# A change to a kernel

A Trainium2 kernel in raw Bass. Each change is traced through the code before it is run; then its result is given, and at the end why.

## The inputs

From the reference program:

~~~python
kernel_name = 'mk_decoder_preln_d4_seqx_r8_21dc7b'
~~~

The reference program's inputs, by name, type and shape:

~~~text
x: float32 [2, 512, 128]
ctx_768: float32 [2, 77, 96]
mask_BxS2_bf1: bool [2, 77]
mask_BxS2_bk0: bool [2, 77]
L0_attn_c_attn_kernel: float32 [384, 128]
L0_attn_c_attn_bias: float32 [384]
L0_attn_c_proj_kernel: float32 [128, 128]
L0_attn_c_proj_bias: float32 [128]
L0_xattn_g_norm: float32 [128]
L0_xattn_null_kv: float32 [2, 64]
L0_xattn_Wq: float32 [128, 1024]
L0_xattn_Wkv: float32 [96, 2048]
L0_xattn_Wout: float32 [1024, 128]
L0_xattn_g_out: float32 [128]
L0_ffn_Wr: float32 [128, 8]
L0_ffn_br: float32 [8]
L0_ffn_W1: float32 [8, 128, 512]
L0_ffn_b1: float32 [8, 512]
L0_ffn_W2: float32 [8, 512, 128]
L0_ffn_b2: float32 [8, 128]
L1_attn_Wq: float32 [128, 16, 64]
L1_attn_Wkv_down: float32 [128, 32]
L1_attn_Wk_up: float32 [32, 16, 64]
L1_attn_Wv_up: float32 [32, 16, 64]
L1_attn_Wout: float32 [16, 64, 128]
L1_xattn_ln_x_g: float32 [96]
L1_xattn_ln_x_b: float32 [96]
L1_xattn_ln_l_g: float32 [128]
L1_xattn_ln_l_b: float32 [128]
L1_xattn_qn_g: float32 [64]
L1_xattn_kn_g: float32 [64]
L1_xattn_Wq: float32 [128, 128]
L1_xattn_Wkv: float32 [256, 96]
L1_xattn_Wlkv: float32 [256, 128]
L1_xattn_Wo: float32 [128, 128]
L1_xattn_bo: float32 [128]
L1_ffn_w_gate: int32 [384, 128]
L1_ffn_w_up: int32 [384, 128]
L1_ffn_w_down: int32 [128, 384]
L2_attn_w_qkv: float32 [384, 128]
L2_attn_w_proj: float32 [128, 128]
L2_attn_b_proj: float32 [128]
L2_xattn_Wq: float32 [128, 128]
L2_xattn_bq: float32 [128]
L2_xattn_Wk: float32 [96, 128]
L2_xattn_bk: float32 [128]
L2_xattn_Wv: float32 [96, 128]
L2_xattn_bv: float32 [128]
L2_xattn_Wo: float32 [128, 128]
L2_xattn_bo: float32 [128]
L2_ffn_norm_weight: float32 [128]
L2_ffn_router_weight: float32 [16, 128]
L2_ffn_router_bias: float32 [16]
L2_ffn_fc1_weight: float32 [16, 512, 128]
L2_ffn_fc1_bias: float32 [16, 512]
L2_ffn_fc2_weight: float32 [16, 128, 512]
L2_ffn_fc2_bias: float32 [16, 128]
L3_attn_conv_w: float32 [128, 4]
L3_attn_Wq: float32 [128, 64]
L3_attn_Wkg: float32 [128, 64]
L3_attn_Wv: float32 [128, 128]
L3_attn_Wg: float32 [128, 128]
L3_attn_bg: float32 [128]
L3_attn_Wout: float32 [128, 128]
L3_attn_aug_balance: float32 [64]
L3_xattn_w_q: float32 [128, 128]
L3_xattn_b_q: float32 [128]
L3_xattn_w_k: float32 [96, 128]
L3_xattn_b_k: float32 [128]
L3_xattn_w_v: float32 [96, 128]
L3_xattn_b_v: float32 [128]
L3_xattn_w_o: float32 [128, 128]
L3_xattn_b_o: float32 [128]
L3_ffn_Wq: float32 [16, 128, 64]
L3_ffn_Wk: float32 [16, 128, 64]
L3_ffn_Wv: float32 [16, 8, 128, 64]
L3_ffn_Wo: float32 [16, 8, 64, 128]
L3_ffn_Wsel_v: float32 [16, 8, 128]
L3_ffn_Wsel_o: float32 [16, 8, 128]
L3_ffn_ln1_g: float32 [128]
L3_ffn_ln1_b: float32 [128]
L3_ffn_ln2_g: float32 [128]
L3_ffn_ln2_b: float32 [128]
L3_ffn_W1: float32 [128, 512]
L3_ffn_b1: float32 [512]
L3_ffn_W2: float32 [512, 128]
L3_ffn_b2: float32 [128]
~~~

## The kernel

This version passes the check below. Parts that the changes do not touch are left out, as marked.

~~~python
from contextlib import ExitStack
import numpy as np
import concourse.bass as bass
import concourse.mybir as mybir
from concourse.alu_op_type import AluOpType as ALU
ACT = mybir.ActivationFunctionType
AX = mybir.AxisListType
F32 = mybir.dt.float32
BF16 = mybir.dt.bfloat16
I32 = mybir.dt.int32
U8 = mybir.dt.uint8
U32 = mybir.dt.uint32
P = 128
B, S = 2, 512
T = B * S
NT = T // P
NQ = S // P
SC, DC = 77, 96
H = 16
BIG = 3.0e38
LAG = 3
# ... lines 22 to 36 left out
        self.before_scores, self.after = before_scores or {}, after or {}
# ... lines 38 to 41 left out
def wait(eng, sem, value):
    if isinstance(value, int) and value <= 0:
        return
    eng.wait_ge(sem, value)
class Chain:
    def __init__(self, eng, sem):
        self.eng, self.sem, self.n = eng, sem, 0
    def done(self, instruction):
        instruction.then_inc(self.sem, 1)
        self.n = self.n + 1
        self.eng.wait_ge(self.sem, self.n)
def item(m, name, bank, times=1):
    m.items[name] = (bank, m.used[bank])
    m.used[bank] += times
def fill(m, pe, name, k=0):
    bank, base = m.items[name]
    wait(pe, m.emptied[bank], base + k)
    return m.ps[bank]
def filled(m, name):
    return m.filled[m.items[name][0]]
def read(m, eng, name, k=0):
    bank, base = m.items[name]
    eng.wait_ge(m.filled[bank], base + k + 1)
    return m.ps[bank]
def emptied(m, name):
    return m.emptied[m.items[name][0]]
def copied(m, eng, name, k=0):
    bank, base = m.items[name]
    eng.wait_ge(m.emptied[bank], base + k + 1)
# ... lines 71 to 74 left out
        last = nc.vector.bn_stats(m.stats[:, t, :], tile(t))
    m.dve.done(last)
    for t in tiles:
        last = nc.vector.bn_aggr(m.moments[:, t, :], m.stats[:, t, :])
    m.dve.done(last)
    half = slice(4 * j, 4 * j + 4)
# ... lines 81 to 100 left out
        last = nc.vector.scalar_tensor_tensor(m.xn[:, t, :], tile(t), m.moments[:, t, 0:1], gain, ALU.subtract, ALU.mult)
# ... lines 102 to 105 left out
        last = nc.vector.scalar_tensor_tensor(dst(t), m.xn[:, t, :], m.rstd[:, t:t + 1], added(t), ALU.mult, ALU.add)
# ... lines 107 to 109 left out
        half = slice(4 * j, 4 * j + 4)
# ... lines 111 to 113 left out
IDLE_BANK = 3
def keep_busy(nc, m, n, bank=IDLE_BANK):
    for _ in range(n):
        nc.tensor.matmul(m.ps[bank][:, 0:P], m.ident[:, :], m.ident[:, :], start=True, stop=True, skip_group_check=True)
def busy_through_norm(nc, pe, m, norm, first, second, third=4):
# ... lines 119 to 127 left out
        bank = fill(m, pe, f"{name}{j}")
# ... lines 129 to 133 left out
        bank = read(m, act, f"{name}{j}")
# ... lines 135 to 142 left out
def attend_tensor(nc, pe, m, a, before=None):
# ... lines 144 to 166 left out
        g, part = divmod(k - LAG, group_steps)
# ... lines 168 to 175 left out
def attend_vector(nc, dve, m, a, before=None):
# ... lines 177 to 193 left out
def attend_scalar(nc, act, m, a, before=None):
# ... lines 195 to 242 left out
        for bank in range(len(T_BANKS)):
# ... lines 244 to 249 left out
    bank, uses, _ = use
# ... lines 251 to 253 left out
    bank, _, count = use
# ... lines 255 to 266 left out
def quad_tensor(nc, pe, m, a, q, k, values, q_ready, v_ready, project):
    quad_scores(nc, pe, m, a, 0, (0, 1), q, k, q_ready)
    for i in range(SETS + 2):
# ... lines 270 to 284 left out
        if 0 <= n < SETS:
# ... lines 286 to 297 left out
            if a.ends_group(n):
                nc.tensor.matmul(m.ps[O_BANK][:, 0:P], m.zeros[:, :], m.ident[:, :], start=False, stop=True,
                                 skip_group_check=True).then_inc(filled(m, f"{a.name}o{group}"), 1)
# ... lines 301 to 311 left out
    bank = turn_filled(eng, m, a.turn[n, kt])
# ... lines 313 to 348 left out
        bank, uses, _ = a.share[group]
# ... lines 350 to 353 left out
def quad_vector(nc, dve, m, a, invert, before=None):
# ... lines 355 to 363 left out
        if before and i in before:
# ... lines 365 to 380 left out
def l0_attn_tensor(nc, pe, m):
# ... lines 382 to 403 left out
    own = lambda g: slice(32 * g, 32 * g + 32)
# ... lines 405 to 411 left out
def complete(nc, pe, m, name):
    for j in range(2):
        nc.tensor.matmul(m.ps[6 + j][:, 0:P], m.zeros[:, :], m.ident[:, :], start=False, stop=True,
                         skip_group_check=True).then_inc(filled(m, f"{name}{j}"), 1)
def tokens_tensor(nc, pe, m, name, x_t, w):
    for j in range(2):
        bank = fill(m, pe, f"{name}{j}")
# ... lines 419 to 430 left out
        bank = read(m, dve, f"{name}{j}")
        last = nc.vector.tensor_tensor(x[:, 4 * j:4 * j + 4, :], x[:, 4 * j:4 * j + 4, :],
                                       bank[:, :].rearrange("p (t d) -> p t d", d=P), ALU.add)
# ... lines 434 to 447 left out
        bank = read(m, act, f"l0ao{b}")
# ... lines 449 to 461 left out
        bank = read(m, dve, f"l0v{j}")
# ... lines 463 to 483 left out
def cross_tensor(nc, pe, m, a):
    nk, units = a.nk, cross_units()
    for k in range(XSTEPS + 3 + NQ):
        if k < XSTEPS:
            b, half, qt = units[k]
# ... lines 489 to 493 left out
        if 0 <= j < XSTEPS:
            b, half, qt = units[j]
# ... lines 496 to 502 left out
        if j >= 0:
            b, half, i = units[j]
# ... lines 505 to 534 left out
def cross_scalar(nc, act, m, a, units=cross_units()):
    nk = a.nk
    for k in range(XSTEPS + 2):
# ... lines 538 to 542 left out
        if j >= 0:
            b, half, qt = units[j]
# ... lines 545 to 567 left out
        bank = fill(m, pe, f"{name}{j}")
# ... lines 569 to 575 left out
        bank = fill(m, pe, f"{turn}{j}")
# ... lines 577 to 582 left out
        bank = read(m, act, f"{name}{j}")
# ... lines 584 to 587 left out
def l0_cross_tensor(nc, pe, m):
# ... lines 589 to 594 left out
        bank = fill(m, pe, f"l0xk{g}")
# ... lines 596 to 599 left out
        bank = fill(m, pe, f"l0xv{n}")
# ... lines 601 to 607 left out
        bank = fill(m, pe, f"l0xq{n}")
# ... lines 609 to 613 left out
    def scores(banks, b, half, qt):
        for e in range(2):
            nc.tensor.matmul(banks[e][:, 0:4 * nk], m.ones_bf[0:1, :], m.mask_row[0:1, b, :], start=True, stop=False,
                             skip_group_check=True)
        for i in range(4):
            g = 4 * half + i
            for e in range(2):
                rows = slice(64 * e, 64 * e + 64)
                last = nc.tensor.matmul(banks[e][:, i * nk:(i + 1) * nk], m.wide[rows, g, b * S + qt * P:b * S + (qt + 1) * P],
                                        m.keys_own[rows, b, g * nk:(g + 1) * nk], start=False, stop=i == 3,
                                        skip_group_check=True)
# ... lines 625 to 628 left out
        bank = fill(m, pe, name)
# ... lines 630 to 641 left out
def l0_cross_scalar(nc, act, m):
# ... lines 643 to 647 left out
        bank = read(m, act, f"l0xk{g}")
# ... lines 649 to 652 left out
        bank = read(m, act, f"l0xv{n}")
# ... lines 654 to 656 left out
        bank = read(m, act, f"l0xq{2 * g}")
# ... lines 658 to 660 left out
    def take_values(n):
        b, half, i = cross_units()[n]
        bank = read(m, act, f"l0xo{n}")
# ... lines 664 to 685 left out
        bank = read(m, dve, f"l0xq{2 * g + 1}")
# ... lines 687 to 701 left out
def over_tiles(row, tiles=NT):
    return row.rearrange("p (o d) -> p o d", o=1).broadcast_to([P, tiles, row.shape[1]])
# ... lines 704 to 738 left out
def l0_ffn_tensor(nc, pe, m):
# ... lines 740 to 745 left out
    bank = fill(m, pe, "l0fr")
    for t in range(NT):
        last = nc.tensor.matmul(bank[:, t * E0:(t + 1) * E0], m.xn_t[:, t * P:(t + 1) * P], w["wr"], start=True, stop=True)
# ... lines 749 to 756 left out
    def begin_output():
        for j in range(2):
            copied(m, pe, f"l0fg{j}")
        for j in range(2):
            bank = fill(m, pe, f"l0fy{j}")
            nc.tensor.matmul(bank[:, :], w["b2"][0:E0, :], m.gate_t[0:E0, j * S:(j + 1) * S], start=True, stop=False,
                             skip_group_check=True)
# ... lines 764 to 814 left out
def l0_ffn_vector(nc, dve, m):
# ... lines 816 to 820 left out
    bank = read(m, dve, "l0fr")
# ... lines 822 to 848 left out
    def one_pass(i):
        for k in range(16):
# ... lines 851 to 853 left out
            gate = m.wide[:, s, at] if isinstance(i, int) else m.wide[:, bass.ds(2 * i + s, 1), at].rearrange("p o n -> p (o n)")
# ... lines 855 to 864 left out
def l1_attn_tensor(nc, pe, m):
    w, a = m.w["l1a"], m.quad["l1a"]
    pe.wait_ge(m.loaded["l1a"], 16)
    bank = fill(m, pe, "l1aa0")
    for h in range(H):
        last = nc.tensor.matmul(bank[:, h * LATENT:(h + 1) * LATENT], w["wq"][0:64, h * P:(h + 1) * P],
                                w["wk_up"][0:64, h * LATENT:(h + 1) * LATENT], start=True, stop=True)
    last.then_inc(filled(m, "l1aa0"), 1)
    bank = fill(m, pe, "l1aw0")
    for h in range(H):
        r, g = divmod(h, GROUP)
        last = nc.tensor.matmul(bank[32 * g:32 * g + 32, r * P:(r + 1) * P], w["wv_up"][0:64, h * LATENT:(h + 1) * LATENT],
                                w["wo"][0:64, h * P:(h + 1) * P], start=True, stop=True, skip_group_check=True)
# ... lines 878 to 882 left out
        bank = fill(m, pe, f"l1al{j}")
        nc.tensor.matmul(bank[:, :], w["down"], m.xn_t[:, j * S:(j + 1) * S], start=True,
                         stop=True).then_inc(filled(m, f"l1al{j}"), 1)
    bank = fill(m, pe, "l1at0")
    for t in range(NT):
        last = nc.tensor.matmul(bank[:, t * LATENT:(t + 1) * LATENT], m.xn_t[:, t * P:(t + 1) * P], w["down"][:, 0:LATENT],
                                start=True, stop=True)
# ... lines 890 to 902 left out
    own = lambda g: slice(32 * g, 32 * g + 32)
# ... lines 904 to 914 left out
    bank = read(m, act, "l1aa0")
    nc.scalar.activation(m.lat_q, bank, ACT.Copy, scale=64 ** -0.5).then_inc(emptied(m, "l1aa0"), 1)
    bank = read(m, act, "l1aw0")
# ... lines 918 to 920 left out
        bank = read(m, act, f"l1al{j}")
        nc.scalar.activation(m.latent_t[:, j * S:(j + 1) * S], bank, ACT.Copy).then_inc(emptied(m, f"l1al{j}"), 1)
    bank = read(m, act, "l1aq0")
# ... lines 924 to 926 left out
        bank = read(m, act, f"l1ao{group}")
# ... lines 928 to 930 left out
        bank = turn_filled(act, m, a.ahead[group])
# ... lines 932 to 938 left out
    bank = read(m, dve, "l1at0")
# ... lines 940 to 960 left out
def l1_cross_tensor(nc, pe, m):
# ... lines 962 to 970 left out
    bank = fill(m, pe, "l1xc0")
    for b in range(B):
        last = nc.tensor.transpose(bank[0:DC, b * SC:(b + 1) * SC], m.context[:, b, :], m.ident[0:SC, 0:SC])
# ... lines 974 to 976 left out
        bank = fill(m, pe, f"l1xd{b}")
# ... lines 978 to 987 left out
    bank = fill(m, pe, "l1xct0")
    for b in range(B):
        last = nc.tensor.transpose(bank[:, b * SC:(b + 1) * SC], m.context_kv[0:SC, b, 0:P], m.ident[0:SC, 0:SC])
# ... lines 991 to 995 left out
    for k in range(XSTEPS + 3):
# ... lines 997 to 1016 left out
        if j >= 0 and (j + 1) % (2 * NQ) == 0:
# ... lines 1018 to 1021 left out
            for n in range(NQ + 1):
                for h in range(2):
# ... lines 1024 to 1027 left out
                    else:
                        last = nc.tensor.matmul(bank[hd, :], m.context_kv[0:SC, b, P + 64 * h:P + 64 * h + 64],
                                                m.tail_pt[0:SC, 2 * b + h, :], start=False, stop=True,
                                                skip_group_check=True)
            last.then_inc(filled(m, f"l1xo{b}"), 1)
    project_out_tensor(nc, pe, m, "l1xo", "l1xy", w["wo"])
def l1_cross_scalar(nc, act, m):
# ... lines 1035 to 1043 left out
    bank = read(m, act, "l1xc0")
    nc.scalar.activation(m.context_norm_t[0:DC, :], bank[0:DC, 0:B * SC], ACT.Copy).then_inc(emptied(m, "l1xc0"), 1)
    for b in range(B):
        bank = read(m, act, f"l1xd{b}")
# ... lines 1048 to 1051 left out
        bank = read(m, act, f"l1xqt{j}")
        nc.scalar.activation(m.q_t[:, j * S:(j + 1) * S], bank[:, :], ACT.Copy,
                             scale=w["qn_g"]).then_inc(emptied(m, f"l1xqt{j}"), 1)
    for j in range(2):
        bank = read(m, act, f"l1xkt{j}")
        for h in range(2):
            own = slice(64 * h, 64 * h + 64)
# ... lines 1059 to 1061 left out
    bank = read(m, act, "l1xct0")
    for h in range(2):
        own = slice(64 * h, 64 * h + 64)
        last = nc.scalar.activation(m.pair_k[own, 1, h, 0:B * SC], bank[own, 0:B * SC], ACT.Copy, scale=w["kn_g"][own, :])
# ... lines 1066 to 1091 left out
        last = nc.vector.bn_stats(m.stats[0:SC, b, :], m.context[:, b, :])
    d.done(last)
    for b in range(B):
        last = nc.vector.bn_aggr(m.moments[0:SC, b, :], m.stats[0:SC, b, :])
# ... lines 1096 to 1100 left out
        last = nc.vector.tensor_scalar(m.context[:, b, :], m.context[:, b, :], m.moments[0:SC, b, 0:1], m.rstd[0:SC, b:b + 1],
                                       ALU.subtract, ALU.mult)
# ... lines 1103 to 1159 left out
def l1_ffn_tensor(nc, pe, m):
# ... lines 1161 to 1165 left out
    part = lambda what, c: m.cast_w[:, what * F1 + c * P:what * F1 + (c + 1) * P]
    for k in range(2 * n + 1):
# ... lines 1168 to 1175 left out
        if q >= 0:
# ... lines 1177 to 1179 left out
            last = nc.tensor.matmul(bank, part(2, c), m.hidden[:, q % 4, :], start=c == 0, stop=c == n - 1,
                                    skip_group_check=True)
# ... lines 1182 to 1218 left out
        bank = fill(m, pe, f"l2ao{b}") if qt == 0 else m.ps[6 + b]
# ... lines 1220 to 1230 left out
def l2_attn_scalar(nc, act, m):
# ... lines 1232 to 1238 left out
        bank = read(m, act, f"l2av{j}")
# ... lines 1240 to 1245 left out
    for b in range(B):
        bank = read(m, act, f"l2ao{b}")
        nc.scalar.activation(m.o_t[:, b * S:(b + 1) * S].rearrange("p (h q) -> p q h", q=NQ),
                             bank[:, :].rearrange("p (q h) -> p q h", q=NQ), ACT.Copy).then_inc(emptied(m, f"l2ao{b}"), 1)
def l2_attn_vector(nc, dve, m):
    w = m.w["l2a"]
    norm_to_turn(nc, dve, m)
    dve.wait_ge(m.loaded["l2a"], 16)
# ... lines 1254 to 1262 left out
def narrow_vector(nc, dve, m, a, stage):
    nk, d = a.nk, m.dve
    for k in range(XSTEPS + 6):
        if k < XSTEPS:
            dve.wait_ge(m.scores_ready, a.s0 + k + 1)
            wait(dve, m.turned_ready, a.s0 + k + 1 - XP_BUFFERS)
# ... lines 1269 to 1271 left out
            if a.clip:
                d.done(nc.vector.tensor_scalar(to, scores, a.clip, -a.clip, ALU.min, ALU.max))
                wait(dve, m.negmax_ready, a.s0 + k - 1)
                nc.vector.tensor_reduce(largest, to, AX.X, ALU.max).then_inc(m.xmax_ready, 1)
            else:
                d.done(nc.vector.tensor_reduce(largest, scores, AX.X, ALU.max))
                spread = m.xmax[:, k % 2, :].rearrange("p (g h o) -> p g h o", g=2, o=1).broadcast_to([P, 2, 4, nk])
                nc.vector.tensor_tensor(to, scores, spread, ALU.subtract).then_inc(m.negmax_ready, 1)
        n = k - 6
        if n >= 0 and n % 2 == 1:
# ... lines 1282 to 1285 left out
            nc.vector.tensor_tensor(m.o_t[:, at], bank[:, 0:P], m.k_t[:, at], ALU.mult).then_inc(emptied(m, f"{stage}o{u}"), 1)
            if a.clip:
                d.done(nc.vector.tensor_reduce(m.numbers[:, u:u + 1], m.k_t[:, at], AX.X, ALU.add))
def narrow_cross(stage, clip=None):
# ... lines 1290 to 1293 left out
    def tensor(nc, pe, m):
        w = start(m)
        pe.wait_ge(m.loaded[stage], 16)
        bank = fill(m, pe, f"{stage}k0")
        nc.tensor.matmul(bank[:, 0:B * SC], w["wk"][0:DC, :], m.context_t[0:DC, :], start=True,
                         stop=True).then_inc(filled(m, f"{stage}k0"), 1)
        bank = fill(m, pe, f"{stage}v0")
# ... lines 1301 to 1315 left out
        own = lambda g: slice(32 * g, 32 * g + 32)
        for k in range(XSTEPS + 5):
            if k < XSTEPS:
                b, half, qt = units[k]
                if clip:
                    wait(pe, m.xmax_ready, k - 1)
                else:
                    wait(pe, m.negmax_ready, a.s0 + k - 1)
# ... lines 1324 to 1331 left out
            if 0 <= n < XSTEPS:
                pe.wait_ge(m.exp_done, a.s0 + n + 1)
                wait(pe, m.cross_taken, a.x0 + n)
# ... lines 1335 to 1339 left out
            if n >= 0 and n % 2 == 1:
# ... lines 1341 to 1346 left out
                for j in range(GROUP):
                    for g in range(GROUP):
                        nc.tensor.matmul(bank[own(g), 0:P], m.values_own[0:SC, b, g, j, :],
                                         m.xpt[0:SC, g // 2, g % 2 * GROUP + j, qt * P:(qt + 1) * P], start=j == 0, stop=False,
                                         skip_group_check=True)
# ... lines 1352 to 1371 left out
    def scalar(nc, act, m):
        w = start(m)
        act.wait_ge(m.loaded[stage], 16)
        bank = read(m, act, f"{stage}k0")
# ... lines 1376 to 1386 left out
    def vector(nc, dve, m):
        w, d = start(m), m.dve
        dve.wait_ge(m.loaded[stage], 16)
# ... lines 1390 to 1398 left out
        bank = read(m, dve, f"{stage}v0")
        nc.vector.tensor_tensor(m.context_kv[0:SC, :, 0:P], bank[0:SC, 0:B * P].rearrange("p (b d) -> p b d", b=B),
                                over_tiles(w["bv"], B)[0:SC], ALU.add).then_inc(emptied(m, f"{stage}v0"), 1)
# ... lines 1402 to 1423 left out
    def gpsimd(nc, pool, m):
# ... lines 1425 to 1433 left out
        if clip:
            for k in range(XSTEPS):
# ... lines 1436 to 1438 left out
                nc.gpsimd.tensor_tensor(heads, heads, largest, ALU.subtract).then_inc(m.negmax_ready, 1)
    return stage, tensor, scalar, vector, gpsimd, None
E2, F2 = 16, 512
CAP = T // E2
# ... lines 1443 to 1454 left out
def l2_ffn_tensor(nc, pe, m):
    w = m.w["l2f"]
    pe.wait_ge(m.loaded["l2f"], 16)
# ... lines 1458 to 1460 left out
    bank = fill(m, pe, "l2fr0")
    for c in range(4):
        last = nc.tensor.matmul(bank[32 * c:32 * c + 32, 0:QUARTER], w["router"], m.xn_t[:, c * QUARTER:(c + 1) * QUARTER],
                                start=True, stop=True)
    last.then_inc(filled(m, "l2fr0"), 1)
    copied(m, pe, "l2fr0")
    bank = fill(m, pe, "l2fl0")
    for half in range(2):
# ... lines 1469 to 1480 left out
    for t in range(NT):
        last = nc.tensor.matmul(bank[:, P:P + E2], m.ones_sq[:, :], m.above_bf[:, t, :], start=False, stop=t == NT - 1,
                                skip_group_check=True)
# ... lines 1484 to 1501 left out
    for k in range(E2 + EXPERT_LAG):
# ... lines 1503 to 1510 left out
        if s >= 0:
# ... lines 1512 to 1515 left out
            half = 64 * (s % 2)
# ... lines 1517 to 1538 left out
def count_to(nc, m, bank, mask):
    last = nc.tensor.matmul(bank[:, 0:P], m.up_to[:, :], mask[:, :, :].rearrange("p t e -> p (t e)"), start=True, stop=False,
                            skip_group_check=True)
    for t in range(NT - 1):
        rest = NT - 1 - t
        last = nc.tensor.matmul(bank[:, (t + 1) * E2:P].rearrange("p (n e) -> p n e", e=E2), m.ones_sq[:, :],
                                mask[:, t:t + 1, :].broadcast_to([P, rest, E2]), start=False, stop=t == NT - 2,
                                skip_group_check=True)
    return last
def l2_ffn_scalar(nc, act, m):
    w = m.w["l2f"]
    act.wait_ge(m.loaded["l2f"], 16)
# ... lines 1551 to 1555 left out
    nc.scalar.activation(m.token_logits[:, :, :].rearrange("p (c h) e -> p c h e", h=2),
                         bank[:, 0:2 * P].rearrange("p (h c e) -> p c h e", h=2, c=4)[:, :, :, 0:E2], ACT.Copy).then_inc(emptied(m, "l2fl0"), 1)
    act.wait_ge(m.router_less_max, 2)
    nc.scalar.activation(m.probs16[:, :, :], m.probs16[:, :, :], ACT.Exp).then_inc(m.router_exp, 1)
    for j in range(2):
        bank = read(m, act, f"l2fx{j}")
        nc.scalar.activation(m.chosen_t[:, j * S:(j + 1) * S], bank, ACT.Copy).then_inc(emptied(m, f"l2fx{j}"), 1)
# ... lines 1563 to 1575 left out
def l2_ffn_vector(nc, dve, m):
    w, d = m.w["l2f"], m.dve
    dve.wait_ge(m.loaded["l2f"], 16)
# ... lines 1579 to 1617 left out
    nc.vector.tensor_tensor(m.place[:, :, :], by_tile(bank[:, 0:P]), each(m.needed[:, :]), ALU.is_le).then_inc(
# ... lines 1619 to 1624 left out
    nc.vector.tensor_tensor(m.place[:, :, :], by_tile(bank[:, 0:P]), m.above_bf[:, :, :], ALU.mult).then_inc(
# ... lines 1626 to 1637 left out
    d.done(nc.vector.tensor_scalar(m.place[:, :, :], m.place[:, :, :], 0.5, None, ALU.is_gt))
    nc.vector.tensor_tensor(m.place[:, :, :], m.place[:, :, :], probs, ALU.mult).then_inc(m.gates_ready, 1)
    dve.wait_ge(m.gates_ready, 2)
    d.done(nc.vector.tensor_reduce(m.per_token[:, 0, :], m.place[:, :, :], AX.X, ALU.add))
# ... lines 1642 to 1644 left out
    for k in range(E2 + EXPERT_LAG):
# ... lines 1646 to 1652 left out
        if s >= 0:
            dve.wait_ge(m.expert_y_ready, s + 1)
            own = slice(64 * (s % 2), 64 * (s % 2) + CAP)
            nc.vector.tensor_tensor(m.v[own, s // 2, :], m.ps[2 + s % 2][own, 0:P],
                                    m.expert_slot[s % EXPERT_SLOTS][own, SLOT_W - P:SLOT_W],
# ... lines 1658 to 1660 left out
    for j in range(2):
        bank = read(m, dve, f"l2fz{j}")
        tiles = slice(4 * j, 4 * j + 4)
        nc.vector.tensor_tensor(m.xn[:, tiles, :], bank.rearrange("p (t d) -> p t d", d=P),
# ... lines 1665 to 1667 left out
        d.done(nc.vector.tensor_tensor(m.x[:, tiles, :], m.x[:, tiles, :], m.xn[:, tiles, :], ALU.add))
        if j == 0:
            half_moments(nc, dve, m, lambda t: m.x[:, t, :], 0)
def l2_ffn_gpsimd(nc, pool, m):
# ... lines 1672 to 1678 left out
    for t in range(NT):
        shape = [P, E2, CAP]
        pool.wait_ge(m.chosen_ready, t + 1)
        split = lambda ap: ap.rearrange("p (e s) -> p e s", s=CAP)
        nc.gpsimd.tensor_tensor(split(m.weighted[:, t, :]), split(m.wide[:, t, :]),
                                m.place[:, t, :].rearrange("p (e o) -> p e o", o=1).broadcast_to(shape),
                                ALU.mult).then_inc(m.weighted_ready, 1)
DK, DV = 4, 8
QKVG = 2 * H * DK + 2 * P
TAPS = 4
FAR = -87.0
def per_head(ap, width):
    return ap.rearrange("p t (h d) -> p t h d", d=width)
# ... lines 1692 to 1733 stand in the diff
def l3_attn_vector(nc, dve, m):
    w, d, g = m.w["l3a"], m.dve, m.gla
    tt, ts, stt = nc.vector.tensor_tensor, nc.vector.tensor_scalar, nc.vector.scalar_tensor_tensor
    dve.wait_ge(m.loaded["l3a"], 16)
    norm_to_turn(nc, dve, m)
    y, e = m.k_t, m.q_t
    taps = lambda n: w["conv"][:, TAPS - n:TAPS - n + 1]
    copied(m, dve, "l3an0")
    ts(y[:, 0:S], m.xn_t[:, 0:S], taps(1), None, ALU.mult).then_inc(m.conv_ready, 1)
# ... lines 1743 to 1770 stand in the diff
    dve.wait_ge(m.sig_aug_ready, 1)
    d.done(tt(o, o, g["aug"], ALU.add))
    total, var = m.place[:, :, :], m.probs16[:, :, :]
# ... lines 1774 to 1805 stand in the diff
    pairs = both.rearrange("p t (h k) -> p t h k", k=DK)
    halved = m.v[:, 2, :].rearrange("p (t h k) -> p t h k", h=H, k=2)
    tt(halved, pairs[:, :, :, 0:2], pairs[:, :, :, 2:4], ALU.add).then_inc(m.past_ready, 1)
    pool.wait_ge(m.past_ready, 3)
    tt(past.rearrange("p t (h o) -> p t h o", o=1), halved[:, :, :, 0:1], halved[:, :, :, 1:2], ALU.add).then_inc(
        m.past_ready, 1)
# ... lines 1812 to 1824 stand in the diff
SPREADS = B * E3
DUOS = NPAIR * B * NQ
ROPE_STEPS = 3
class Duo:
    def __init__(self):
        self.turn, self.ahead, self.gates = {}, {}, {}
        at = [0] * len(T_BANKS_3)
        def use(table, key):
            bank = sum(at) % len(T_BANKS_3)
            table[key] = (bank, at[bank], sum(at))
            at[bank] += 1
        for i in range(DUOS + 2):
            if 0 <= i - 1 < DUOS:
# ... lines 1838 to 1852 left out
def duo_bank(pe, m, use):
    bank, uses, _ = use
    wait(pe, m.duo_taken[bank], uses)
# ... lines 1856 to 1860 left out
def duo_raw(m, what, j):
    return (m.q_t, m.k_t)[what][:, j * S:(j + 1) * S]
# ... lines 1863 to 1866 left out
def duo_scores(nc, pe, m, n):
# ... lines 1868 to 1870 left out
    wait(pe, m.duo_exp, 2 * (n - 1))
    for e in range(2):
        own = slice(64 * e, 64 * e + 64)
        nc.tensor.matmul(m.ps[2 * (n % 2) + e], m.pair_rope[own, r % 2, 0, b * S + qt * P:b * S + (qt + 1) * P],
                         m.pair_rope[own, r % 2, 1, b * S:(b + 1) * S], start=True, stop=True).then_inc(m.duo_scores, 1)
def duo_tensor(nc, pe, m):
    a = m.duo
    duo_scores(nc, pe, m, 0)
    for i in range(DUOS + 2):
# ... lines 1880 to 1891 left out
        if 0 <= n < DUOS:
# ... lines 1893 to 1909 left out
            if qt == NQ - 1:
                nc.tensor.matmul(m.ps[O_BANK][:, 0:P], m.zeros[:, :], m.ident[:, :], start=False, stop=True,
                                 skip_group_check=True).then_inc(filled(m, f"l3fo{group}"), 1)
# ... lines 1913 to 1925 left out
def duo_take(copy, eng, m, n, e):
    wait(eng, m.duo_values, n - 1)
    bank = duo_filled(eng, m, m.duo.turn[n, e])
    copy(m.duo_pt[:, n % 2, e, :], bank).then_inc(m.duo_taken[m.duo.turn[n, e][0]], 1)
def duo_scalar(nc, act, m):
# ... lines 1931 to 1933 left out
    for i in range(DUOS + 3):
# ... lines 1935 to 1943 left out
        if a.ends_group(i - 3):
# ... lines 1945 to 1947 left out
            copy(m.wide[:, r, b * S:(b + 1) * S], bank).then_inc(emptied(m, f"l3fo{group}"), 1)
# ... lines 1949 to 1987 left out
def choose_two(nc, dve, m, u, first, second, best, falling):
    d, tt, reduce = m.dve, nc.vector.tensor_tensor, nc.vector.tensor_reduce
# ... lines 1990 to 2025 left out
def duo_rope(nc, pool, m, r):
    w = m.w["l3f"]
    both = lambda ap: ap.rearrange("p (o s) -> p o s", o=1).broadcast_to([P, 2, S])
    halves = lambda ap: ap.rearrange("p (o s) -> p o s", s=S)
    for what in range(2):
# ... lines 2031 to 2034 left out
        nc.gpsimd.tensor_tensor(raw, raw, both(cos), ALU.mult).then_inc(m.rope_done, 1)
        nc.gpsimd.tensor_tensor(turned_raw, turned_raw, both(sin), ALU.mult).then_inc(m.rope_done, 1)
        pool.wait_ge(m.rope_done, done + 2)
        wait(pool, m.duo_scores, 2 * B * NQ * (r - 1))
        nc.gpsimd.tensor_tensor(halves(m.pair_rope[:, r % 2, what, :]), raw, turned_raw, ALU.add).then_inc(m.rope_done, 1)
def duo_turn_features(sp, m, r):
    for what in range(2):
        sp.wait_ge(m.raw_ready, 4 * r + 2 * what + 2)
        wait(sp, m.rope_done, ROPE_STEPS * (2 * (r - 1) + what + 1) if r else 0)
# ... lines 2044 to 2104 left out
def l3_ffn_tensor(nc, pe, m):
    w = m.w["l3f"]
    pe.wait_ge(m.loaded["l3f"], 16)
# ... lines 2108 to 2144 left out
    for k in range(NPAIR * SPREADS):
# ... lines 2146 to 2149 left out
        nc.tensor.matmul(m.ps[6 + b], m.slots[:, r % 2, e * P:(e + 1) * P], m.gated[:, k % 4, :], start=False, stop=False,
                         skip_group_check=True).then_inc(m.spread_used, 1)
# ... lines 2152 to 2180 left out
def l3_ffn_scalar(nc, act, m, dram):
    w = m.w["l3f"]
    act.wait_ge(m.loaded["l3f"], 16)
    turn_scalar(nc, act, m, "l3fn")
    for n in range(4):
        act.wait_ge(m.pick_ready, n + 1)
        part = picked(m, n)
        nc.scalar.activation(part, part, ACT.Exp, scale=-1.0).then_inc(m.pick_exp, 1)
    for what in range(2):
        for j in range(2):
            bank = read(m, act, f"l3fq{2 * what + j}")
            nc.scalar.activation(duo_raw(m, what, j), bank, ACT.Copy).then_inc(m.raw_ready, 1)
# ... lines 2193 to 2196 left out
    for n in range(3, MIXES * NPAIR, 4):
# ... lines 2198 to 2205 left out
        if second_pair(n - 3):
# ... lines 2207 to 2209 left out
            nc.scalar.activation(duo_raw(m, what, j), bank, ACT.Copy).then_inc(m.raw_ready, 1)
# ... lines 2211 to 2213 left out
    for r in range(2, NPAIR):
        act.wait_ge(m.spread_used, SPREADS * (r - 1))
        act.dma_start(m.slots[:, r % 2, 0:E3 * P], dram["s_l3o"][r]).then_inc(m.slot_in[r % 2], 16)
        if r == 2:
            for j in range(2):
                act.wait_ge(m.late_gates, j + 1)
                nc.scalar.activation(m.gate_rows[0:P // 2, 1, j * S:(j + 1) * S], m.ps[4 + j][0:P // 2, :],
                                     ACT.Copy).then_inc(m.late_gates_taken, 1)
# ... lines 2222 to 2232 left out
def l3_ffn_vector(nc, dve, m):
    w, d = m.w["l3f"], m.dve
    tt, ts, reduce = nc.vector.tensor_tensor, nc.vector.tensor_scalar, nc.vector.tensor_reduce
    dve.wait_ge(m.loaded["l3f"], 16)
    norm_to_turn(nc, dve, m)
    def clamp(n):
        bank = read(m, dve, f"l3fs{n}")
        ts(picked(m, n), bank.rearrange("p (t g) -> p t g", g=P), FAR, None, ALU.max).then_inc(emptied(m, f"l3fs{n}"), 1)
# ... lines 2241 to 2258 left out
    for n in range(MIXES * NPAIR):
        if n % 4 != 3:
# ... lines 2261 to 2263 left out
            gate = m.pick_v[:, t, (2 * pair + h) * E3:(2 * pair + h + 1) * E3]
            tt(by_feature(mixed[:, n % 4, :]), by_feature(m.ps[n % MIX_BANKS]),
               gate.rearrange("p (o e) -> p o e", o=1).broadcast_to([P, 64, E3]), ALU.mult).then_inc(m.mixed_by_dve, 1)
# ... lines 2267 to 2272 left out
    for k in range(NPAIR * SPREADS):
        u, b = divmod(k, 2)
        dve.wait_ge(m.rows_in[u % ROW_BUFFERS], m.rows_in0[u % ROW_BUFFERS] + 32 * (u // ROW_BUFFERS + 1))
        wait(dve, m.spread_used, k - 3)
# ... lines 2277 to 2300 left out
def l3_ffn_gpsimd(nc, pool, m):
# ... lines 2302 to 2305 left out
    pool.wait_ge(m.loaded["l3f"], 16)
# ... lines 2307 to 2328 left out
def plan(m):
# ... lines 2330 to 2334 left out
    def narrow(stage, values):
        m.values0[stage] = values
        for name, times in (("k", 1), ("v", 1), ("n", 2), ("q", 2), ("o", B * NQ)):
            run(stage + name, times)
        if stage == "l2x":
            run("l2xg", 1)
            run("l2xh", 1)
        run(stage + "y", 2)
    def run(name, times):
        for n in range(times):
            item(m, f"{name}{n}", 6 + n % 2)
# ... lines 2346 to 2350 left out
    for name, times in (("l0xk", NPAIR), ("l0xv", 2 * B), ("l0xn", 2), ("l0xq", 2 * NPAIR), ("l0xo", 2 * NPAIR),
                        ("l0xy", 2), ("l0xz", 2)):
        run(name, times)
    run("l0fn", 2)
# ... lines 2355 to 2357 left out
    run("l0fy", 2)
    run("l0fz", 2)
    item(m, "l1aa0", 6)
    item(m, "l1aw0", 7)
    run("l1an", 2)
    run("l1al", 2)
    run("l1at", 1)
# ... lines 2365 to 2369 left out
    m.quad["l1a"] = Quad("l1a", SETS, m.quad["l0a"].turns_end, NQ, project_ahead=True)
    run("l1ay", 2)
    run("l1az", 2)
    for name, times in (("l1xn", 2), ("l1xq", 2), ("l1xk", 2), ("l1xv", 2), ("l1xc", 1), ("l1xd", 2), ("l1xqt", 2),
                        ("l1xkt", 2), ("l1xct", 1), ("l1xo", 2), ("l1xy", 2)):
        run(name, times)
    run("l1fn", 2)
    run("l1fy", 2)
    run("l1fz", 2)
    for name in ("n", "q", "k", "v", "o", "y"):
        run(f"l2a{name}", 2)
    narrow("l2x", 0)
    for name, times in (("l2fn", 2), ("l2fr", 1), ("l2fl", 1), ("l2fp", 1), ("l2fc", 1), ("l2fd", 1), ("l2fx", 2), ("l2fw", 2 * NT), ("l2fy", 2),
# ... lines 2383 to 2389 stand in the diff
    run("l3fn", 2)
    run("l3fs", 4)
    run("l3fq", 4)
    for n in range(4):
        item(m, f"l3fk{n}", 6)
    for group in range(B * NPAIR):
        item(m, f"l3fo{group}", O_BANK)
    m.duo = Duo()
    for name in ("y", "z", "m", "u", "w"):
        run(f"l3f{name}", 2)
    m.slot0 = {"l0f": 0}
    at = E0 // 2
# ... lines 2402 to 2406 left out
    own = cross = 0
    for stage, kind, steps in (("l0x", "cross", XSTEPS), ("l1x", "cross", XSTEPS), ("l2a", "self", B * NQ), ("l2x", "cross", XSTEPS),
                               ("l3x", "cross", XSTEPS)):
        m.steps0[stage], m.half0[stage], m.cross0[stage] = own + cross, own // 2, cross
        if kind == "self":
            own += steps
        else:
            cross += steps
def build(nc, shapes, dram, out):
    m = Core()
    with ExitStack() as ctx:
        def sb(name, shape, dt=F32):
            return ctx.enter_context(nc.sbuf_tensor(name, shape, dt))
        def sem(name):
            return ctx.enter_context(nc.semaphore(name))
        m.psum = ctx.enter_context(nc.psum_tensor("psum", [P, 8, S], F32))
        m.ps = [m.psum[:, b, :] for b in range(8)]
        m.x = sb("x", [P, NT, P])
        m.xn = sb("xn", [P, NT, P])
        m.xn_t = sb("xn_t", [P, T])
        m.q_t = sb("q_t", [P, T])
        m.k_t = sb("k_t", [P, T])
# ... lines 2429 to 2433 left out
        m.wide = sb("wide", [P, NPAIR, T])
        m.head_vals = m.wide[:, 4:8, :].rearrange("p n (t d) -> p n t d", d=P)
        m.latent_q = m.wide[:, 4:8, :]
        m.lat_q, m.lat_out = m.k_t[:, 0:S], m.k_t[:, S:T]
# ... lines 2438 to 2513 left out
        m.gated = flat[:, 0:2048].rearrange("p (n s) -> p n s", s=S)
# ... lines 2515 to 2534 left out
        m.var = sb("var", [P, NT])
# ... lines 2536 to 2543 left out
        m.weights, m.w, m.loaded = {}, {}, {}
        widths = [sum(n for _, n in parts) for parts in shapes.values()]
        arenas = [sb(f"weights{n}", [P, max(widths[n::2], default=1)]) for n in range(2)]
        m.spread_rows = row_tiles + [arenas[0][:, 0:T], m.q_t[:, :], m.k_t[:, :], m.v[:, :, :].rearrange("p t d -> p (t d)"),
                                     m.o_t[:, :], m.context_v[:, 0, :], m.context_v[:, 1, :]] + [heads[:, n, :] for n in range(4)]
        for stage, parts in shapes.items():
            width = sum(n for _, n in parts)
            m.weights[stage] = arenas[len(m.weights) % 2][:, 0:width]
            m.loaded[stage] = sem(f"loaded_{stage}")
            at, m.w[stage] = 0, {}
            for name, n in parts:
                m.w[stage][name] = m.weights[stage][:, at:at + n]
                at += n
        m.consts = [("ident", m.ident[:, :]), ("future", m.wide[:, 2, 0:P]),
                    ("rows4", m.rows4[:, :]),
                    ("cols4", m.cols4[:, :, :]), ("zeros", m.zeros[:, :]),
                    ("share", m.share[:, :]), ("ones_col", m.ones_col[:, :]), ("ones_row", m.ones_row[:, :]), ("minus_half", m.minus_half[:, :])]
        m.n_consts = len(m.consts)
        m.filled = {b: sem(f"filled{b}") for b in (6, 7)}
        m.emptied = {b: sem(f"emptied{b}") for b in (6, 7)}
        m.conv_done = sem("conv_done")
        m.conv_ready = sem("conv_ready")
        m.gate_size_ready = sem("gate_size_ready")
        m.decay_ready = sem("decay_ready")
# ... lines 2568 to 2574 stand in the diff
        m.gla_gated = sem("gla_gated")
        m.gla_exp = sem("gla_exp")
        m.head_var_ready = sem("head_var_ready")
        m.head_rstd_ready = sem("head_rstd_ready")
        m.pick_exp = sem("pick_exp")
        m.pick_ready = sem("pick_ready")
        m.out_gates_ready = sem("out_gates_ready")
        m.late_gates = sem("late_gates")
        m.late_gates_taken = sem("late_gates_taken")
        m.mixed_ready = sem("mixed_ready")
        m.mixed_by_dve = sem("mixed_by_dve")
        m.mixed_by_act = sem("mixed_by_act")
        m.mixed_gated = sem("mixed_gated")
        m.mixed_halved = sem("mixed_halved")
        m.mixed_added = sem("mixed_added")
        m.rope_done = sem("rope_done")
        m.raw_ready = sem("raw_ready")
# ... lines 2592 to 2677 left out
        def _(sp):
# ... lines 2679 to 2687 left out
            for n in range(2):
                sp.dma_start(m.weights[stages[n]], dram[f"w_{stages[n]}"]).then_inc(m.loaded[stages[n]], 16)
# ... lines 2690 to 2711 left out
        def _(act):
            act.wait_ge(m.consts_in, 16 * m.n_consts)
            nc.scalar.activation(m.ident_bf[:, :], m.ident[:, :], ACT.Copy).then_inc(m.consts_cast, 1)
            nc.scalar.activation(m.future_bf[:, :], m.wide[:, 2, 0:P], ACT.Copy).then_inc(m.consts_cast, 1)
# ... lines 2716 to 2822 left out
def constants():
    head = np.arange(P) // (P // H)
    own = (head[:, None] == np.arange(H + 1)[None, :]).astype(np.float32)
# ... lines 2826 to 2863 left out
~~~

## The check

Each version is built for the chip and then run in the instruction-level simulator with its race detector on. The run must end, and the outputs must be finite and agree with the reference within bounds. A version can fail by a data race, a semaphore race, a deadlock, NaN or inf, wrong values, a read of memory that it has not written, or a refusal by the build. The simulator fills memory that was never written with NaN and refuses most reads of bytes that still belong to an earlier tile.

## Change 1, to the kernel above

~~~diff
--- before.py
+++ after.py
@@ -1692,42 +1692,65 @@
 def over_head(ap, width):
     t = ap.shape[1]
     return ap.rearrange("p t (h o) -> p t h o", o=1).broadcast_to([P, t, H, width])
+def gla_banks(m, what):
+    return m.psum[:, 2 * what:2 * what + 2, :].rearrange("p a (t n) -> p (a t) n", n=P)
 def l3_attn_tensor(nc, pe, m):
     w = m.w["l3a"]
     pe.wait_ge(m.loaded["l3a"], 16)
     busy_through_norm(nc, pe, m, 12, 12, 6)
     turn_tensor(nc, pe, m, "l3an")
-    for t in range(NT):
-        if t % NQ == 0:
-            pe.wait_ge(m.conv_done, t // NQ + 1)
-        bank = fill(m, pe, f"l3ap{t}")
-        nc.tensor.matmul(bank[:, 0:QKVG], m.k_t[:, t * P:(t + 1) * P], w["wqkvg"], start=True,
-                         stop=True).then_inc(filled(m, f"l3ap{t}"), 1)
+    for what in range(3):
+        for j in range(2):
+            if what == 0:
+                pe.wait_ge(m.conv_done, j + 1)
+            bank = m.ps[2 * what + j]
+            if what == 2:
+                row = w["bg"][0:1, :].rearrange("p (o n) -> p o n", o=1).broadcast_to([1, NQ, P])
+                nc.tensor.matmul(bank, m.ones_row[0:1, :], row, start=True, stop=False, skip_group_check=True)
+            for t in range(NQ):
+                last = nc.tensor.matmul(bank[:, t * P:(t + 1) * P], m.k_t[:, (NQ * j + t) * P:(NQ * j + t + 1) * P],
+                                        w["wqkvg"][:, what * P:(what + 1) * P], start=what < 2, stop=True,
+                                        skip_group_check=True)
+            last.then_inc(m.gla_made, 1)
+    keep_busy(nc, m, 8, 7)
+    pe.wait_ge(m.keys_ready, 1)
+    keep_busy(nc, m, 10, 7)
+    pe.wait_ge(m.aug_ready, 1)
+    keep_busy(nc, m, 8, 7)
+    pe.wait_ge(m.past_ready, 6)
+    keep_busy(nc, m, 12, 7)
     pe.wait_ge(m.centred, 1)
-    keep_busy(nc, m, 12)
+    keep_busy(nc, m, 14, 7)
     turn_tensor(nc, pe, m, "l3am")
     turned(nc, m, pe, "l3am")
     tokens_tensor(nc, pe, m, "l3ay", m.xn_t, w["wo"])
 def l3_attn_scalar(nc, act, m):
     turn_scalar(nc, act, m, "l3an")
+    g = m.gla
     for j in range(2):
         act.wait_ge(m.conv_ready, j + 1)
         y = m.k_t[:, j * S:(j + 1) * S]
         nc.scalar.activation(y, y, ACT.Silu).then_inc(m.conv_done, 1)
-    for t in range(NT):
-        bank = read(m, act, f"l3ap{t}")
-        nc.scalar.activation(m.wide[:, t, 0:QKVG], bank[:, 0:QKVG], ACT.Copy).then_inc(emptied(m, f"l3ap{t}"), 1)
-    decay = m.gla["decay"]
+    decay = g["decay"]
     act.wait_ge(m.gate_size_ready, 2)
     nc.scalar.activation(decay, decay, ACT.Exp, scale=-1.0).then_inc(m.gla_exp, 1)
     act.wait_ge(m.gla_exp, 1)
     nc.scalar.activation(decay, decay, ACT.Ln, bias=m.ones_col[:, :]).then_inc(m.gla_exp, 1)
     act.wait_ge(m.decay_ready, 1)
     nc.scalar.activation(decay, decay, ACT.Exp, scale=1.0 / 16.0).then_inc(m.gla_exp, 1)
-    act.wait_ge(m.gla_biased, 2)
-    nc.scalar.activation(m.gla["sig_g"], m.gla["g"], ACT.Sigmoid).then_inc(m.sig_g_ready, 1)
+    act.wait_ge(m.gla_made, 3)
+    nc.scalar.activation(g["v"][:, 0:NQ], gla_banks(m, 1)[:, 0:NQ, :], ACT.Copy).then_inc(m.gla_copied, 1)
+    for j in range(2):
+        act.wait_ge(m.gla_made, 5 + j)
+        half = slice(NQ * j, NQ * j + NQ)
+        nc.scalar.activation(g["sig_g"][:, half], gla_banks(m, 2)[:, half, :], ACT.Silu).then_inc(m.sig_g_ready, 1)
     act.wait_ge(m.aug_ready, 1)
-    nc.scalar.activation(m.gla["aug"], m.gla["aug"], ACT.Sigmoid).then_inc(m.sig_aug_ready, 1)
+    nc.scalar.activation(g["aug"], g["aug"], ACT.Sigmoid).then_inc(m.sig_aug_ready, 1)
+    act.wait_ge(m.centred, 1)
+    for j in range(2):
+        wait(act, m.gla_gated, j)
+        half = slice(NQ * j, NQ * j + NQ)
+        nc.scalar.activation(g["tmp"][:, half], gla_banks(m, 2)[:, half, :], ACT.Square).then_inc(m.gla_squared, 1)
     act.wait_ge(m.head_var_ready, 1)
     nc.scalar.activation(m.probs16[:, :, :], m.probs16[:, :, :], ACT.Sqrt).then_inc(m.head_rstd_ready, 1)
     turn_scalar(nc, act, m, "l3am")
@@ -1743,28 +1766,32 @@
     d.done(ts(e[:, 0:S], m.xn_t[:, 0:S], taps(2), None, ALU.mult))
     copied(m, dve, "l3an1")
     stt(y[:, S:T], m.xn_t[:, S:T], taps(1), e[:, 0:S], ALU.mult, ALU.add).then_inc(m.conv_ready, 1)
-    q, gate, v, decay, k, qk = g["q"], g["gate"], g["v"], g["decay"], g["k"], g["qk"]
-    for j in range(2):
-        for t in range(NQ):
-            copied(m, dve, f"l3ap{NQ * j + t}")
+    decay, k, qk = g["decay"], g["k"], g["qk"]
+    q, gate = gla_banks(m, 0)[:, :, 0:64], gla_banks(m, 0)[:, :, 64:P]
+    v, o = gla_banks(m, 1), gla_banks(m, 2)
+    for j in range(2):
         half = slice(NQ * j, NQ * j + NQ)
+        dve.wait_ge(m.gla_made, j + 1)
         d.done(ts(k[:, half], gate[:, half], -1.0, None, ALU.mult))
         tt(decay[:, half], gate[:, half], k[:, half], ALU.max).then_inc(m.gate_size_ready, 1)
-    dve.wait_ge(m.gate_size_ready, 2)
-    d.done(ts(k, gate, 0.0, None, ALU.min))
-    d.done(tt(qk, q, over_tiles(w["aug_balance"]), ALU.mult))
     dve.wait_ge(m.gla_exp, 2)
-    tt(decay, k, decay, ALU.subtract).then_inc(m.decay_ready, 1)
+    stt(decay, gate, 0.0, decay, ALU.min, ALU.subtract).then_inc(m.decay_ready, 1)
+    dve.wait_ge(m.decay_ready, 1)
+    d.done(tt(gate, q, over_tiles(w["aug_balance"]), ALU.mult))
     dve.wait_ge(m.gla_exp, 3)
     ts(k, decay, -1.0, 1.0, ALU.mult, ALU.add).then_inc(m.keys_ready, 1)
     dve.wait_ge(m.keys_ready, 1)
-    own, augs = m.place[:, :, :], m.probs16[:, :, :]
-    d.done(tt(qk, qk, k, ALU.mult))
+    own, augs, second = m.place[:, :, :], m.probs16[:, :, :], slice(NQ, NT)
+    both = m.v[:, 0:2, :].rearrange("p a (b n) -> p (a b) n", n=H * DK)
+    tt(both, q[:, second], decay[:, second], ALU.mult).then_inc(m.past_ready, 1)
+    d.done(tt(qk, gate, k, ALU.mult))
     d.done(nc.vector.tensor_reduce(augs, per_head(qk, DK), AX.X, ALU.add))
+    dve.wait_ge(m.gla_made, 4)
+    dve.wait_ge(m.gla_copied, 1)
     tt(per_head(g["aug"], DV), over_head(augs, DV), per_head(v, DV), ALU.mult).then_inc(m.aug_ready, 1)
     d.done(stt(qk, q, DK ** -0.5, k, ALU.mult, ALU.mult))
     d.done(nc.vector.tensor_reduce(own, per_head(qk, DK), AX.X, ALU.add))
-    o, second = g["o"], slice(NQ, NT)
+    dve.wait_ge(m.sig_g_ready, 2)
     d.done(tt(per_head(o, DV), over_head(own, DV), per_head(v, DV), ALU.mult))
     dve.wait_ge(m.past_ready, 6)
     d.done(tt(o[:, second], o[:, second], g["tmp"][:, second], ALU.add))
@@ -1774,32 +1801,29 @@
     d.done(nc.vector.tensor_reduce(total, per_head(o, DV), AX.X, ALU.add))
     stt(per_head(o, DV), over_head(total, DV), -1.0 / DV, per_head(o, DV), ALU.mult, ALU.add).then_inc(m.centred, 1)
     dve.wait_ge(m.centred, 1)
-    d.done(tt(g["tmp"], o, o, ALU.mult))
+    gated = g["aug"]
+    tt(gated[:, second], o[:, second], g["sig_g"][:, second], ALU.mult).then_inc(m.gla_gated, 1)
+    dve.wait_ge(m.gla_squared, 1)
+    tt(gated[:, 0:NQ], o[:, 0:NQ], g["sig_g"][:, 0:NQ], ALU.mult).then_inc(m.gla_gated, 1)
+    dve.wait_ge(m.gla_gated, 2)
+    dve.wait_ge(m.gla_squared, 2)
     d.done(nc.vector.tensor_reduce(var, per_head(g["tmp"], DV), AX.X, ALU.add))
     d.done(ts(var, var, 1.0 / DV, 1e-5, ALU.mult, ALU.add))
     nc.vector.reciprocal(var, var).then_inc(m.head_var_ready, 1)
     dve.wait_ge(m.head_rstd_ready, 1)
-    dve.wait_ge(m.gla_gated, 2)
     for j in range(2):
         half = slice(NQ * j, NQ * j + NQ)
-        tt(per_head(m.xn[:, half, :], DV), per_head(g["aug"][:, half], DV), over_head(var[:, half, :], DV),
+        tt(per_head(m.xn[:, half, :], DV), per_head(gated[:, half], DV), over_head(var[:, half, :], DV),
            ALU.mult).then_inc(m.xn_ready, 1)
     m.turns_dve += 2
     add_to_x(nc, dve, m, "l3ay")
 def l3_attn_gpsimd(nc, pool, m):
-    w, g = m.w["l3a"], m.gla
+    g = m.gla
     tt = nc.gpsimd.tensor_tensor
     norm_gpsimd(nc, pool, m)
-    pool.wait_ge(m.loaded["l3a"], 16)
-    for j in range(2):
-        for t in range(NQ):
-            copied(m, pool, f"l3ap{NQ * j + t}")
-        part = g["g"][:, NQ * j:NQ * j + NQ]
-        tt(part, part, w["bg"].rearrange("p (o n) -> p o n", o=1).broadcast_to([P, NQ, P]), ALU.add).then_inc(m.gla_biased, 1)
     second = slice(NQ, NT)
     pool.wait_ge(m.keys_ready, 1)
     past, both = m.gla_past[:, :, :], m.v[:, 0:2, :].rearrange("p a (b n) -> p (a b) n", n=H * DK)
-    tt(both, g["q"][:, second], g["decay"][:, second], ALU.mult).then_inc(m.past_ready, 1)
     pool.wait_ge(m.past_ready, 1)
     tt(both, both, g["k"][:, 0:NQ], ALU.mult).then_inc(m.past_ready, 1)
     pool.wait_ge(m.past_ready, 2)
@@ -1812,13 +1836,9 @@
     pool.wait_ge(m.past_ready, 4)
     nc.gpsimd.tensor_scalar(past, past, DK ** -0.5, None, ALU.mult).then_inc(m.past_ready, 1)
     pool.wait_ge(m.past_ready, 5)
+    pool.wait_ge(m.gla_copied, 1)
     tt(per_head(g["tmp"][:, second], DV), over_head(past, DV), per_head(g["v"][:, 0:NQ], DV), ALU.mult).then_inc(
         m.past_ready, 1)
-    pool.wait_ge(m.sig_g_ready, 1)
-    tt(g["sig_g"], g["sig_g"], g["g"], ALU.mult).then_inc(m.gla_gated, 1)
-    pool.wait_ge(m.gla_gated, 1)
-    pool.wait_ge(m.centred, 1)
-    tt(g["aug"], g["o"], g["sig_g"], ALU.mult).then_inc(m.gla_gated, 1)
 E3, ROT, F3 = 8, 32, 512
 GROUPS3 = 4
 MIXES = 2 * NT
@@ -2383,7 +2403,6 @@
                         ("l2fz", 2)):
         run(name, times)
     run("l3an", 2)
-    run("l3ap", NT)
     run("l3am", 2)
     run("l3ay", 2)
     narrow("l3x", 2)
@@ -2568,7 +2587,9 @@
         m.keys_ready = sem("keys_ready")
         m.aug_ready = sem("aug_ready")
         m.past_ready = sem("past_ready")
-        m.gla_biased = sem("gla_biased")
+        m.gla_made = sem("gla_made")
+        m.gla_copied = sem("gla_copied")
+        m.gla_squared = sem("gla_squared")
         m.sig_g_ready = sem("sig_g_ready")
         m.sig_aug_ready = sem("sig_aug_ready")
         m.centred = sem("centred")
~~~

### Trace

1. Hunks in order.
- `gla_banks(m, what)` views PSUM banks 2·what and 2·what+1 as [128, 8, 128].
- The tensor function fills banks 0 to 5 directly, counts `gla_made`, and adds `keep_busy(..., 7)` groups behind `keys_ready`, `aug_ready`, `past_ready` and `centred`.
- The scalar function drops the `l3ap` copies. It copies half of v, applies Silu to banks 4 and 5, and squares o.
- The vector function reads q, gate and v from PSUM, keeps o in banks 4 and 5, writes `both`, and takes over gating.
- Pool loses the bias add, the first `both` product and the gating, and gains a `gla_copied` wait.
- `l3ap` leaves the plan. `gla_biased` becomes `gla_made`, `gla_copied` and `gla_squared`.

2. Shapes. QKVG = 2·16·4 + 256 = 384, so `what` = 0, 1, 2 takes columns 0:128, 128:256 and 256:384: q with gate, v, and g. Output `bank[:, t*P:(t+1)*P]` ends at 512 for t = 3, which is one bank. Merging `(a t)` is regular, since 4·128 equals the 512-element bank step. Tile index NQ·j+t matches view index 4j+t.

3. Accumulation bits. For `what < 2` every tile has `start=True`. The Trainium skill's PSUM page says this clears bits over the whole bank but not data. Tile 0's data survives tiles 1 to 3, and nothing adds to it. For `what == 2` the bias matmul starts the whole bank, K=1 by 128 by 512 columns, setting all bits. The four tile matmuls with `start=False` then add. The result is bias plus projection, as the removed Pool add gave. Both K=1 operands start at partition 0. The moving view is [1, 4, 128] and the output [128, 512], with equal counts of 512. Whether the builder demands equal ranks is not shown. Row 0 of `bg` is the bias, because the old code used every row as the same broadcast.

4. `gla_made` values: banks 0, 1, 2, 3, 4, 5 give 1 to 6. PE completes matmuls in order, so the increment on the fourth tile covers the first three. Vector j=0 waits 1 and reads bank 0 while PE writes bank 1; j=1 waits 2. Scalar waits 3 for bank 2, then 5 and 6 for banks 4 and 5. Each reader is behind its bank's last write.

5. Does `keep_busy(..., 7)` hit a live bank 7? `l3an1` is emptied by Scalar. Vector waits `copied(m, dve, "l3an1")` before `conv_ready` 2, which gates `conv_done` 2, and PE waits for that at j=1. The bank is free. Removing `l3ap` shifts bases for all later items together, because `item` counts them. The new `keep_busy` calls touch no `filled` count.

6. Decay path. Vector writes k = -gate and decay = max(gate, k), raising `gate_size_ready` to 2. Scalar makes exp, then ln(1+·), at `gla_exp` 2. Then `stt(decay, gate, 0.0, decay, ALU.min, ALU.subtract)` gives min(gate,0) minus the log, the same as the old pair. The overwrite of `gate` by q·balance follows `wait_ge(m.decay_ready, 1)`, so that read is finished. Scalar never reads `gate`. k is rewritten only after `gla_exp` 3, which lies behind `gate_size_ready` 2.

7. Operand rules. Vector may take one PSUM tensor input:
- `tt(gate, q, aug_balance)`: q only.
- `tt(qk, gate, k)`: gate only.
- `stt(qk, q, ..., k)`: q only.
- aug and o products: v only, since `augs` and `own` are SBUF.
- o additions, centring and gating: o only.
PSUM writes to gate and o are fp32. Pool reads `g["k"]`, `g["v"]`, `past` and `m.v` and writes `tmp`, never PSUM.

8. Who writes `g["v"]` now? Scalar writes tiles 0:4 and increments `gla_copied`; Pool reads only `[:, 0:NQ]` after that wait. Tiles 4:8 of the SBUF copy have no remaining printed reader. Does Vector's read of v collide with this copy in bank 2? `dve.wait_ge(m.gla_copied, 1)` stands before its first v read. Bank 3 is complete at `gla_made` 4, also waited for.

9. `past_ready`: Vector gives 1, Pool gives 2 to 6, each step behind the previous value. Vector's product reads `q[:, second]` in bank 1 and decay after `gla_exp` 3. `both` on the two engines is the same [128, 4, 64] view, and Pool waits 1 before touching it. The waits for 6 on Vector and PE are attainable.

10. Banks 4 and 5. Vector overwrites g with o only after `sig_g_ready` 2, so both Silu reads are finished. Silu(g) equals the removed sigmoid(g)·g. After `centred`, Scalar squares bank 4 while Vector gates bank 5. Vector enters bank 4 after `gla_squared` 1, and Scalar enters bank 5 after `gla_gated` 1. Neither bank ever has two engines at once. The reduce of `tmp` waits `gla_squared` 2.

11. SBUF reuse there. The Square overwrites `tmp`, whose second half Vector read in a `d.done` add before `centred`. `gated` is `g["aug"]`, whose sigmoid was consumed by `d.done(tt(o, o, g["aug"], ALU.add))`. The xn product waits `gla_gated` 2 and `head_rstd_ready` 1. Variance from squares of centred o over 8 is unchanged.

12. Deadlock. PE finishes all six banks before waiting for keys. Vector reaches `keys_ready` through `gla_exp` 3, and Scalar then reaches `gla_copied` and `sig_g_ready` without needing Vector's later work. `aug_ready` is issued before Vector waits for `sig_g_ready`. The crossed squares and gates start with a skipped zero wait on one side and an unconditional product on the other. No cycle forms.

13. Earlier and later bank users. Vector's expert reads of banks 2 and 3 precede its norm, hence `conv_done`. Default idle matmuls use bank 3, whose v reads end before `centred`; PE waits for that before `l3am`. Banks 0 to 5 are last read before xn is published, which `l3am` depends on.

14. Could the gla buffers alias `k_t`? PE now reads `k_t` up to `gla_made` 6, while k and decay are written from `gla_made` 1 and sig_g from 5. Under the old code sig_g came after every projection. The `m.gla` layout is left out, so an overlap can neither be shown nor excluded.

15. Pool's dropped `loaded` wait guarded only `bg`, which Pool no longer reads.

16. Weighing: no printed line yields a fault. The riskiest new access is Vector and Scalar sharing banks 4 and 5 after centring, closed by `wait(act, m.gla_gated, j)` and `dve.wait_ge(m.gla_squared, 1)`. The remaining doubts are the unseen layout of the gla buffers and the rank of the bias operand. The forecast is a pass.

Verdict before the run: it passes the check (chance of passing: 80 in 100).

### Result

The version passed the check. It also gave the right result on a Trainium2 chip.

## Why change 1 passed

A near version failed with a data race:

~~~text
PsumBankConflict: PSUM bank conflict (core 0): Activation READ(psum) and the earlier DVE READ(psum) both use PSUM bank 1, partitions 0-31, and nothing orders them: the earlier instruction is DVE instruction #1158 and engine Activation is only synchronized with DVE instructions through #1155.
[cut]
~~~

From that version to this one (the hunks that bear on the fault; one other is left out):

~~~diff
--- before.py
+++ after.py
@@ -1727,11 +1727,9 @@
 def l3_attn_scalar(nc, act, m):
     turn_scalar(nc, act, m, "l3an")
-    g, second = m.gla, slice(NQ, NT)
+    g = m.gla
     for j in range(2):
         act.wait_ge(m.conv_ready, j + 1)
         y = m.k_t[:, j * S:(j + 1) * S]
         nc.scalar.activation(y, y, ACT.Silu).then_inc(m.conv_done, 1)
-    act.wait_ge(m.gla_made, 2)
-    nc.scalar.activation(g["q"][:, second], gla_banks(m, 0)[:, second, 0:64], ACT.Copy).then_inc(m.gla_copied, 1)
     decay = g["decay"]
     act.wait_ge(m.gate_size_ready, 2)
@@ -1750,5 +1748,8 @@
     nc.scalar.activation(g["aug"], g["aug"], ACT.Sigmoid).then_inc(m.sig_aug_ready, 1)
     act.wait_ge(m.centred, 1)
-    nc.scalar.activation(g["tmp"], gla_banks(m, 2), ACT.Square).then_inc(m.gla_squared, 1)
+    for j in range(2):
+        wait(act, m.gla_gated, j)
+        half = slice(NQ * j, NQ * j + NQ)
+        nc.scalar.activation(g["tmp"][:, half], gla_banks(m, 2)[:, half, :], ACT.Square).then_inc(m.gla_squared, 1)
     act.wait_ge(m.head_var_ready, 1)
     nc.scalar.activation(m.probs16[:, :, :], m.probs16[:, :, :], ACT.Sqrt).then_inc(m.head_rstd_ready, 1)
@@ -1781,12 +1782,14 @@
     ts(k, decay, -1.0, 1.0, ALU.mult, ALU.add).then_inc(m.keys_ready, 1)
     dve.wait_ge(m.keys_ready, 1)
-    own, augs = m.place[:, :, :], m.probs16[:, :, :]
+    own, augs, second = m.place[:, :, :], m.probs16[:, :, :], slice(NQ, NT)
+    both = m.v[:, 0:2, :].rearrange("p a (b n) -> p (a b) n", n=H * DK)
+    tt(both, q[:, second], decay[:, second], ALU.mult).then_inc(m.past_ready, 1)
     d.done(tt(qk, gate, k, ALU.mult))
     d.done(nc.vector.tensor_reduce(augs, per_head(qk, DK), AX.X, ALU.add))
     dve.wait_ge(m.gla_made, 4)
+    dve.wait_ge(m.gla_copied, 1)
     tt(per_head(g["aug"], DV), over_head(augs, DV), per_head(v, DV), ALU.mult).then_inc(m.aug_ready, 1)
     d.done(stt(qk, q, DK ** -0.5, k, ALU.mult, ALU.mult))
     d.done(nc.vector.tensor_reduce(own, per_head(qk, DK), AX.X, ALU.add))
-    second = slice(NQ, NT)
     dve.wait_ge(m.sig_g_ready, 2)
     d.done(tt(per_head(o, DV), over_head(own, DV), per_head(v, DV), ALU.mult))
@@ -1800,6 +1803,9 @@
     dve.wait_ge(m.centred, 1)
     gated = g["aug"]
-    d.done(tt(gated, o, g["sig_g"], ALU.mult))
+    tt(gated[:, second], o[:, second], g["sig_g"][:, second], ALU.mult).then_inc(m.gla_gated, 1)
     dve.wait_ge(m.gla_squared, 1)
+    tt(gated[:, 0:NQ], o[:, 0:NQ], g["sig_g"][:, 0:NQ], ALU.mult).then_inc(m.gla_gated, 1)
+    dve.wait_ge(m.gla_gated, 2)
+    dve.wait_ge(m.gla_squared, 2)
     d.done(nc.vector.tensor_reduce(var, per_head(g["tmp"], DV), AX.X, ALU.add))
     d.done(ts(var, var, 1.0 / DV, 1e-5, ALU.mult, ALU.add))
@@ -1817,8 +1823,6 @@
     norm_gpsimd(nc, pool, m)
     second = slice(NQ, NT)
-    pool.wait_ge(m.gla_copied, 1)
     pool.wait_ge(m.keys_ready, 1)
     past, both = m.gla_past[:, :, :], m.v[:, 0:2, :].rearrange("p a (b n) -> p (a b) n", n=H * DK)
-    tt(both, g["q"][:, second], g["decay"][:, second], ALU.mult).then_inc(m.past_ready, 1)
     pool.wait_ge(m.past_ready, 1)
     tt(both, both, g["k"][:, 0:NQ], ALU.mult).then_inc(m.past_ready, 1)
@@ -1833,5 +1837,5 @@
     nc.gpsimd.tensor_scalar(past, past, DK ** -0.5, None, ALU.mult).then_inc(m.past_ready, 1)
     pool.wait_ge(m.past_ready, 5)
-    pool.wait_ge(m.gla_copied, 2)
+    pool.wait_ge(m.gla_copied, 1)
     tt(per_head(g["tmp"][:, second], DV), over_head(past, DV), per_head(g["v"][:, 0:NQ], DV), ALU.mult).then_inc(
         m.past_ready, 1)
~~~

The easiest place to break was two engines reading one PSUM bank. In the near version Activation waited only for `m.gla_made` 2, then copied `gla_banks(m, 0)[:, second, 0:64]`, which is bank 1. At that point Vector reads `gate[:, half]` of bank 1, for `k` and for the max. The message names a DVE read and an Activation read of bank 1. The Activation side must be this copy, its only printed read of that bank here. DVE #1158 is likely one of the two j = 1 gate reads.

The passing version deletes the copy. Vector computes `tt(both, q[:, second], decay[:, second], ALU.mult)` itself, so Vector alone reads banks 0 and 1, and Pool takes over at `past_ready` 1.

Three more orderings differ between the versions. `dve.wait_ge(m.gla_copied, 1)` holds Vector's v reads behind Activation's copy from bank 2. `wait(act, m.gla_gated, j)` and `dve.wait_ge(m.gla_squared, 1)`, now placed between the two gating products, make Square and gating swap banks 4 and 5. The near version lacked the first two waits, and had the `gla_squared` wait only after one gating product over both banks; the printed message reports on none of these.

The rule comes from the PSUM page and agrees with the message: two engines on one bank and quadrant collide, reads against reads included. Disjoint columns do not help.

The trace in hindsight. The forecast was right. Step 10 decided it for banks 4 and 5, and step 8 for bank 2. For bank 1, step 6 says "Scalar never reads `gate`" and step 9 places the q product on Vector. Both are true, but the trace never states outright that Activation has left banks 0 and 1, which is the near version's fault. Step 14's doubt about the unseen `m.gla` layout is settled by the clean detector run, and step 3's doubt about operand rank by the successful build. Step 3 inferred the contents of `bg` from the old broadcast. Step 13 leaned on left-out lines and covered earlier readers of banks 2 and 3 only; the pass supports it for this schedule.

To carry over. When matmul results are consumed straight from PSUM instead of from an SBUF copy, list every engine that reads each bank and find the wait between each pair, even when both only read and their columns differ.
